# A change to a kernel

A Trainium2 kernel in raw Bass. Each change is traced through the code before it is run; then its result is given, and at the end why.

## The inputs

From the reference program:

~~~python
kernel_name = 'mk_adj_ffn_d2_adj_r2_33fd1d'
~~~

The reference program's inputs, by name, type and shape:

~~~text
x: float32 [128, 64, 128]
adj: float32 [128, 64, 64]
L0_gnn_weight: float32 [128, 128]
L0_gnn_bias: float32 [128]
L0_ffn_ln1_w: float32 [128]
L0_ffn_ln2_w: float32 [128]
L0_ffn_wq: float32 [128, 128]
L0_ffn_wk: float32 [64, 128]
L0_ffn_wv: float32 [64, 128]
L0_ffn_wo: float32 [128, 128]
L0_ffn_router_w: float32 [8, 128]
L0_ffn_w1: float32 [8, 341, 128]
L0_ffn_w2: float32 [8, 128, 341]
L0_ffn_w3: float32 [8, 341, 128]
L1_gnn_weight: float32 [128, 128]
L1_gnn_bias: float32 [128]
L1_ffn_router_w1: float32 [128, 64]
L1_ffn_router_b1: float32 [64]
L1_ffn_router_w2: float32 [64, 6]
L1_ffn_router_b2: float32 [6]
L1_ffn_expert_w1: float32 [6, 128, 128]
L1_ffn_expert_b1: float32 [6, 128]
L1_ffn_expert_w2: float32 [6, 128, 128]
L1_ffn_expert_b2: float32 [6, 128]
L1_ffn_expert_w3: float32 [6, 128, 128]
L1_ffn_expert_b3: float32 [6, 128]
~~~

## The kernel

This version passes the check below. Parts that the changes do not touch are left out, as marked.

~~~python
from contextlib import ExitStack
import numpy as np
import concourse.bass as bass
from concourse import mybir
P = 128
NB, NN, C = 128, 64, 128
TOK = NB * NN
TG = 4
GT = TG * P
NG = TOK // GT
GR = GT // NN
NH, HD = 4, 32
NE0, HID = 8, 341
HIDP = HID + 1
KC = 3
NE1, RH = 6, 64
R = 2 * P
# ... lines 18 to 49 left out
        self.sem, self.names = sem, names.split()
    def at(self, name, g):
        return g * len(self.names) + (self.names.index(name) + 1)
# ... lines 53 to 58 left out
def build(nc, x, adj_t, gnn0_w, gnn0_b, ln1, ln2, wqkv, wo, router0, w13, w2, gnn1_w, gnn1_b,
# ... lines 60 to 63 left out
    V, S, T, G = nc.vector, nc.scalar, nc.tensor, nc.gpsimd
# ... lines 65 to 68 left out
    gates_dram = [nc.dram_tensor(f"gates_dram{i}", (NE1, GT), f32, kind="Internal").ap() for i in range(2)]
# ... lines 70 to 73 left out
    with ExitStack() as whole:
# ... lines 75 to 78 left out
        sb, sem = sb_in(whole), sem_in(whole)
        all_banks = whole.enter_context(nc.psum_tensor("banks", [P, 8 * 512], f32))
        banks = [all_banks[:, i * 512:(i + 1) * 512] for i in range(8)]
# ... lines 82 to 99 left out
        rr2, deg_raw, deg_out, flat_last = sb("rr2", [P, NG * TG]), sb("deg_raw", [16, GT]), sem("deg_out"), sem("flat_last")
        REST14 = (4, 2, 5, 1, 7)
        with ExitStack() as ctx:
            sb, sem = sb_in(ctx), sem_in(ctx)
            gw, gb, wo_sb, wo_n = sb("gw", [P, C]), sb("gb", [P, C]), sb("wo_sb", [P, C + NE0]), sb("wo_n", [P, C])
# ... lines 105 to 109 left out
            xn, tT, yn, yT, junk = (sb(n, [P, TG, C]) for n in ("xn", "tT", "yn", "yT", "junk"))
            adjt = [sb(f"adjt{i}", [P, TG, C]) for i in range(2)]
            hp = [sb(f"hp{i}", [P, TG, C]) for i in range(4)]
            hT = sb("hT", [P, GT])
            qk_cos, qk_sin, qk_rot = (sb(n, [P, 2, GT]) for n in ("qk_cos", "qk_sin", "qk_rot"))
# ... lines 115 to 136 left out
            B_GNNT, B_GNN, B_HT, B_V = 3, 2, 2, 3
# ... lines 138 to 151 left out
            in_order("ln_st ln_mv ln_var ln_nm", "mv1 var1 nmr inv ratio", "max sub", "lg top topi topf oh sel rk ohr", "slotf slot dtop", "qks qkc qkr vl", "x1 st1",
                     "pqs pks pq", *"ln_pow xn gnnT tT gnn rstd1 hp hT hTc pk v vd scores exp prT prTc y rden yn yT yTc wo f2 ssq ssv rms flat ssum rank deg".split())
# ... lines 154 to 164 left out
            with nc.Block() as block:
                @block.sync
                def _(sp):
                    def load_x(b):
                        for g in LN[b]:
                            sp.dma_start(base_all[:, g * TG:(g + 1) * TG, :], x[g * GT:(g + 1) * GT, :].rearrange("(t p) c -> p t c", p=P)).then_inc(ld_x[b], 16)
                    def load_adj(g):
# ... lines 172 to 175 left out
                        rows = adj_t[g * GT:(g + 1) * GT, :].rearrange("(t b m) n -> b m t n", b=2, m=NN)
# ... lines 177 to 207 left out
                def _(pool):
# ... lines 209 to 237 left out
                    def rstd1(g):
                        if g is not None:
                            pool.wait_ge(at["var1"], upto("var1", g + 1))
# ... lines 241 to 269 left out
                def _(act):
                    for dst, src in ((gw[:, :], gnn0_w), (gb[:, :], gnn0_b.partition_broadcast(P)), (ln[:, 0:1], ln1), (ln[:, 1:2], ln2)):
# ... lines 272 to 282 left out
                    def tT_(g):
                        if g is not None:
                            act.wait_ge(at["gnnT"], upto("gnnT", g + 1))
                            if exists(g - 1):
                                act.wait_ge(at["gnn"], upto("gnn", g))
                            S.activation(tT[:, :, :], banks[B_GNNT][:, :], ACT.Copy).then_inc(at["tT"], 1)
# ... lines 289 to 372 left out
                def _(dve):
                    def bias_rows():
# ... lines 375 to 379 left out
                        V.tensor_tensor(gb2[NN // 2:, :], gb[NN // 2:NN, :], gb2[NN // 2:, :].bitcast(f32), ALU.subtract).then_inc(dve_w, 1)
# ... lines 381 to 412 left out
                    def x1_(g):
                        if g is not None:
                            dve.wait_ge(at["gnn"], upto("gnn", g + 1))
                            V.tensor_tensor(tiles(base_all, g), banks[B_GNN][:, :].rearrange("p (t c) -> p t c", t=TG), tiles(base_all, g), ALU.add).then_inc(at["x1"], 1)
# ... lines 417 to 428 left out
                    def var1(g):
                        if g is not None:
                            dve.wait_ge(at["mv1"], upto("mv1", g + 1))
                            V.tensor_scalar(var_b[:, g, 0, :], tiles(mv_b, g)[:, :, 1], 1e-5, None, ALU.add)
                            V.tensor_scalar(var_b[:, g, 1, :], tiles(mv_b, g)[:, :, 1], 1.0 + 1e-6, 1e-11, ALU.mult, ALU.add).then_inc(at["var1"], 1)
# ... lines 434 to 467 left out
                    def sub(g):
                        if g is not None:
# ... lines 470 to 472 left out
                            V.tensor_tensor(sc[:, :, :, :].rearrange("p t h s -> p h t s"), scored,
                                            mx[:, :, :].unsqueeze(3).broadcast_to([P, NH, TG, NN]), ALU.subtract).then_inc(at["sub"], 1)
# ... lines 475 to 544 left out
                    def dtop_(g):
                        if g is not None:
                            dve.wait_ge(at["top"], upto("top", g + 1))
                            V.tensor_tensor(tiles(top_all, g), top[g % 2][:, :, :], top[g % 2][:, :, 0:1].broadcast_to([P, TG, 8]), ALU.subtract).then_inc(at["dtop"], 1)
# ... lines 549 to 572 left out
                    def body(g, new):
# ... lines 574 to 577 left out
                        var1(g[2])
# ... lines 579 to 630 left out
                def _(pe):
                    def gnnT(g):
                        if g is not None:
# ... lines 634 to 636 left out
                            elif exists(g - 1):
                                pe.wait_ge(at["tT"], upto("tT", g))
# ... lines 639 to 643 left out
                    def gnn(g):
                        if g is not None:
# ... lines 646 to 652 left out
                            pe.wait_ge(at["tT"], upto("tT", g + 1))
                            T.matmul(banks[B_GNN][:, :], one2[0:NN // 2 + 1, :], gb2[0:NN // 2 + 1, :].unsqueeze(1).broadcast_to([NN // 2 + 1, TG, P]),
                                     start=True, stop=False)
                            for t in range(TG):
                                last = T.matmul(banks[B_GNN][:, t * P:(t + 1) * P], tT[:, t, :], gw[:, :], start=False, stop=t == TG - 1)
                            last.then_inc(at["gnn"], 1)
# ... lines 659 to 690 left out
                    def pks(g):
                        if g is not None:
                            if exists(g + 2):
                                pe.wait_ge(at["tT"], upto("tT", g + 3))
# ... lines 695 to 805 left out
                    def body(g, new):
# ... lines 807 to 813 left out
                        gnn(g[2])
# ... lines 815 to 843 left out
        with ExitStack() as ctx:
# ... lines 845 to 847 left out
            xT_hi, xT_lo = sb("xT_hi", [P, 2, R], f32r), sb("xT_lo", [P, 2, R], f32r)
            w_hi, w_lo = sb("w_hi", [P, 2, 2 * HIDP], f32r), sb("w_lo", [P, 2, 2 * HIDP], f32r)
# ... lines 850 to 857 left out
            gw, gb = sb("gw1", [P, C]), sb("gb1", [P, C])
# ... lines 859 to 868 left out
            gate_now = [sb(f"gate_c{i}", [P, 2 * TG]) for i in range(2)]
            deg = [sb(f"deg{i}", [P, TG]) for i in range(2)]
            f3_hi = [sb(f"f3_hi{i}", [P, GT], f32r) for i in range(2)]
            f3_lo = [sb(f"f3_lo{i}", [P, GT], f32r) for i in range(2)]
            gate_bc = [f2_all[:, i * NE1 * TG:(i + 1) * NE1 * TG, :].rearrange("p (n t) c -> p n (t c)", n=NE1) for i in range(2)]
            ew1 = gate_bc[0][:, :, :].rearrange("p n t -> p (n t)")[:, 0:NE1 * C]
            x2a, x2, xn, xb, tT, f3, ob = (sb(n, [P, TG, C]) for n in ("x2a", "x2", "xn_c", "xb_c", "tT_c", "f3", "ob"))
            xscale = sb("xscale", [P, TG])
            upto = x2[:, :, :].rearrange("p t c -> p (t c)")[:, 0:MB * 8].rearrange("p (j e) -> p j e", e=8)
            work = x2a[:, :, :].rearrange("p t c -> p (t c)")
            below, reached, longer8 = work[:, 0:MB], work[:, MB:3 * MB].rearrange("p (n j) -> p n j", n=2), work[:, 192:320].rearrange("p (n a b) -> p n a b", n=2, a=8)
            passed, longer, order8, hit, hit_no = (work[:, 320 + n * 16:336 + n * 16].rearrange("p (n e) -> p n e", n=2) for n in range(5))
            row_no, n_passed, nth, exp_no, real_no, shift = (work[:, 400 + n * 2:402 + n * 2] for n in range(6))
# ... lines 882 to 890 stand in the diff
            rhT = sb("rhT", [P, GT])
            lg, top, topi = sb("lg_c", [P, TG, 8]), sb("top_c", [P, TG, 8]), sb("topi_c", [P, TG, 8], u32)
            topf, oh, dtop, etop = sb("topf_c", [P, TG, 2]), sb("oh_c", [P, TG, 2, 8]), sb("dtop_c", [P, TG, 8]), sb("etop_c", [P, TG, 8])
            z, zr, pk, dp, ep, e1 = sb("z_c", [P, TG]), sb("zr", [P, TG]), sb("pk", [P, TG, 2]), sb("dp", [P, TG]), sb("ep", [P, TG]), sb("e1", [P, TG])
            rk, ohr, gate = sb("rk", [P, TG, 2]), sb("ohr_c", [P, TG, 2, 8]), sb("gate", [P, TG, 32])
            h1 = [w[:, 1, 0:2, :].rearrange("p c r -> p (c r)") for w in (act1, prod)] + [sb("h1_2", [P, GT])[:, :]]
            h1 = [h1[0], h1[1], h1[2], h1[0], xs[:, 2:4, :, :].rearrange("p u t c -> p (u t c)"), h1[2]]
            h2 = [f[:, :, :].rearrange("p t c -> p (t c)") for f in flat] + [act1[:, 0, 0:2, :].rearrange("p c r -> p (c r)")]
            h2g = [xs[:, 0:2, :, :].rearrange("p u t c -> p (u t c)"), ys[:, :, :, :].rearrange("p u t c -> p (u t c)"),
# ... lines 900 to 907 stand in the diff
            ld_w, ld_adj = sem("ld_w1"), [sem(f"ld_adj_c{i}") for i in range(2)]
            zeroed, prepared = sem("zeroed1"), sem("prepared")
            gathered = [sem(f"gathered{i}") for i in range(2)]
            gates_loaded = [sem(f"gates_loaded{i}") for i in range(2)]
            gates_first = [sem(f"gates_first{i}") for i in range(2)]
            gates_stored, stored = sem("gates_stored"), sem("stored")
            NW = 17
            B_AT, B_GNN, B_F3T, B_RH, B_LOGITS, B_GATET = 2, 6, 5, 2, (7, 2), 0
            B_A, B_B = (5, 7, 5, 3, 4, 7), (5, 0, 1, 6, 0, 3)
            B_C, B_OT = 1, 3
            FIRST_F3 = "rh"
            FIRST_M, LAST_M = 0, "m5"
            DEEP = 6
            EVEN = DEEP + DEEP % 2
            at = signals(sem, "pick held add0 add1 st0 mv0 var0 rstd0 scale xn xb aT tT gnn x3 "
                              "st1 mv1 var1 rstd1 f3 f3T hi lo rh rhr logits "
                              "etop ep gateT gTt gTc eb oTc oT ob")
            per = {n[0].rstrip("012345"): Steps(sem("per_" + n[0]), " ".join(n)) for n in (
                ("a4", "a2", "a1", "a0", "a3", "a5"),
# ... lines 927 to 933 stand in the diff
            def reused(engine, by, n, g):
                if n >= 3:
                    engine.wait_ge(per[by].sem, per[by].at(f"{by}{n - 3}", g))
                elif has(g - 1):
                    engine.wait_ge(per[by].sem, per[by].at(f"{by}{n + 3}", g - 1))
            def quarter(k, u):
                return (k // 4 + 1) * 16 if isinstance(k, int) else (k - u) * 4 + 16
            def half(k, u):
                return (k // 2 + 1) * 16 if isinstance(k, int) else (k - u % 2) * 8 + 16
            def blocks(engine, body, skew):
                for k in range(LEAD):
                    body(k, k % 4)
                with engine.Fori(LEAD // 4, LOOPED // 4) as j:
# ... lines 947 to 952 left out
            def later(g, n):
                return None if isinstance(g, int) and g < n else g
# ... lines 955 to 975 left out
            with nc.Block() as block:
                @block.sync
                def _(sp):
# ... lines 979 to 1014 left out
                    def lda(g, p):
                        if g is not None:
# ... lines 1017 to 1020 left out
                            src = adj_t[bass.ds(g * GT, GT), :].rearrange("(t b m) n -> b m t n", b=2, m=NN)
# ... lines 1022 to 1028 left out
                    def gld(g, p):
                        if g is not None:
                            if has(g - 2):
                                sp.wait_ge(per["m"].sem, per["m"].at(LAST_M, g - 2))
# ... lines 1033 to 1035 left out
                    def store(g):
                        if g is not None:
                            sp.wait_ge(at["ob"], g + 1)
                            sp.dma_start(out[bass.ds(g * GT, GT), :].rearrange("(t p) c -> p t c", p=P), ob[:, :, :]).then_inc(stored, 16)
                    def body(g, p):
                        lda(later(g[0], 2), p[0])
# ... lines 1042 to 1064 left out
                def _(pool):
# ... lines 1066 to 1079 left out
                    def weights():
# ... lines 1081 to 1088 left out
                        for dst, src in ((gw[:, :], gnn1_w), (gb[:, :], gnn1_b.partition_broadcast(P)), (rw1[:, 0:RH], r1_w1), (rw1[:, RH:P], r1_w1),
# ... lines 1090 to 1103 left out
                        for i, n in enumerate(SPLIT):
                            G.tensor_copy(ew2_hi[:, i * C:(i + 1) * C], ew2[:, n * C:(n + 1) * C]).then_inc(prepared, 1)
                        pool.wait_ge(prepared, 4 + len(SPLIT))
                        for i, n in enumerate(SPLIT):
                            w = ew2[:, n * C:(n + 1) * C]
                            G.tensor_tensor(ew2_lo[:, i * C:(i + 1) * C], w, ew2_hi[:, i * C:(i + 1) * C].bitcast(f32), ALU.subtract).then_inc(prepared, 1)
                        for low, w, high in ((ew1_lo, ew1, ew1_hi), (rw1_lo, rw1, rw1_hi), (eb3_s, eb3, eb3_hi)):
                            G.tensor_tensor(low[:, :], w[:, :], high[:, :].bitcast(f32), ALU.subtract).then_inc(prepared, 1)
                        pool.wait_ge(prepared, 7 + 2 * len(SPLIT))
                        G.tensor_copy(eb3_s[0:16, :], eb3_hi[0:16, :].bitcast(f32)).then_inc(prepared, 1)
                        pool.wait_ge(prepared, 8 + 2 * len(SPLIT))
# ... lines 1115 to 1144 left out
                            pool.wait_ge(at["var0"], g + 1)
                            if has(g - 1):
                                pool.wait_ge(at["scale"], g)
                            G.tensor_tensor(rs_a[:, :], var_a[:, :], mhalf[:, 0:TG], ALU.pow).then_inc(at["rstd0"], 1)
                    def rstd1(g):
                        if g is not None:
                            pool.wait_ge(at["var1"], g + 1)
                            if has(g - 1):
                                pool.wait_ge(at["f3"], g)
                            G.tensor_tensor(rs_b[:, :], var_b[:, :], mhalf[:, 0:TG], ALU.pow).then_inc(at["rstd1"], 1)
                    def low(n, g):
                        if g is not None:
                            pool.wait_ge(per["ra"].sem, per["ra"].at(f"ra{n}", g))
# ... lines 1158 to 1165 stand in the diff
                                gt(n, 2, p[0])
                            rstd1(0)
                            for n in range(4, 7):
                                gt(n, 2, p[0])
                            rstd0(1)
                            xb_(1)
                        else:
                            rstd1(g[2])
                            gt(0, g[0], p[0])
                            gt(1, g[0], p[0])
                            xb_(g[1])
                            gt(2, g[0], p[0])
                            rstd0(g[1])
# ... lines 1179 to 1186 left out
                def _(act):
# ... lines 1188 to 1197 left out
                    def weight_hi(k, u):
# ... lines 1199 to 1202 left out
                        S.activation(w_hi[:, u % 2, :], w_raw[:, u, :], ACT.Copy).then_inc(w_hi_done, 1)
                    def block_of(k, u):
# ... lines 1205 to 1207 left out
                        if live(k, 0):
# ... lines 1209 to 1211 left out
                            S.activation(xT_hi[:, u % 2, :], banks[0][:, 0:R], ACT.Copy, scale=ln[:, 1:2]).then_inc(hi_done, 1)
# ... lines 1213 to 1224 left out
                    def ra(n, g):
                        if g is not None:
                            act.wait_ge(per["a"].sem, per["a"].at(f"a{n}", g))
                            if n in (1, 4):
                                if has(g - 1):
                                    act.wait_ge(per["b"].sem, per["b"].at(f"b{n}", g - 1))
                            else:
                                reused(act, "b", n, g)
                            if n in SPLIT:
                                S.activation(h1_hi[n], banks[B_A[n]][:, :], ACT.Relu, bias=eb1[:, n:n + 1])
                            S.activation(h1[n][:, :], banks[B_A[n]][:, :], ACT.Relu, bias=eb1[:, n:n + 1]).then_inc(per["ra"].sem, 1)
                    def rb(n, g):
                        if g is not None:
                            act.wait_ge(per["b"].sem, per["b"].at(f"b{n}", g))
                            reused(act, "m", n, g)
                            S.activation(h2[n % 3][:, :], banks[B_B[n]][:, :], ACT.Relu, bias=eb2[:, n:n + 1]).then_inc(per["rb"].sem, 1)
                    def tT_(g):
                        if g is not None:
                            act.wait_ge(at["aT"], g + 1)
                            if has(g - 1):
                                act.wait_ge(at["gnn"], g)
                            S.activation(tT[:, :, :], banks[B_AT][:, :], ACT.Copy).then_inc(at["tT"], 1)
                    def hi(g, p):
                        if g is not None:
                            act.wait_ge(at["f3T"], g + 1)
                            if has(g - 2):
                                act.wait_ge(per["a"].sem, per["a"].at("a5", g - 2))
# ... lines 1252 to 1270 left out
                    def gTc(g, p):
                        if g is not None:
                            act.wait_ge(at["gateT"], g + 1)
                            if has(g - 2):
                                act.wait_ge(gates_loaded[p], pair(g, p) - 16)
                                act.wait_ge(at["eb"], g - 1)
                            if first(g):
                                act.wait_ge(zeroed, 7)
                            S.activation(gateT[p][:, :], banks[B_GATET][:, 0:P], ACT.Copy).then_inc(at["gTt"], 1)
                            for t in range(TG):
                                last = S.activation(gateS[p][32 * t:32 * t + 24, t * P:(t + 1) * P], banks[B_GATET][32 * t:32 * t + 24, 0:P], ACT.Copy)
                            last.then_inc(at["gTc"], 1)
                    def oTc(g):
                        if g is not None:
                            act.wait_ge(at["eb"], g + 1)
                            if has(g - 1):
                                act.wait_ge(at["oT"], g)
                            S.activation(oT[:, :], banks[B_C][:, :], ACT.Copy).then_inc(at["oTc"], 1)
                    def body(g, p):
# ... lines 1290 to 1297 stand in the diff
                        rb(1, g[1])
                        hi(later(g[0], 1), p[0])
                        ra(5, g[1])
                        rb(2, g[1])
                        rhr(g[0])
                        rb(4, g[1])
                        ra(4, g[0])
                        etop_(g[0])
                        ra(2, g[0])
                        ep_(g[0])
                        rb(3, g[1])
                    blocks(act, block_of, 1)
                    hi(0, 0)
# ... lines 1311 to 1314 left out
                def _(dve):
# ... lines 1316 to 1320 left out
                    def table_of_blocks(step):
                        if step == 0:
# ... lines 1323 to 1331 left out
                            link(V.tensor_tensor(nth[:, :], cst[:, C_POS:C_POS + 2], n_passed[:, :], ALU.subtract))
                            link(V.tensor_tensor(longer[:, :, :], nblk[:, :].unsqueeze(1).broadcast_to([P, 2, 8]),
                                                 row_no[:, :].unsqueeze(2).broadcast_to([P, 2, 8]), ALU.is_gt))
                        elif step == 1:
# ... lines 1336 to 1338 left out
                            link(V.tensor_tensor(order8[:, :, :], order8[:, :, :], nth[:, :].unsqueeze(2).broadcast_to([P, 2, 8]), ALU.subtract))
# ... lines 1340 to 1344 left out
                        elif step == 3:
                            link(V.scalar_tensor_tensor(shift[:, :], row_no[:, :], -float(DUM), nth[:, :], ALU.add, ALU.subtract))
# ... lines 1347 to 1353 left out
                    def x3_tile(t):
# ... lines 1355 to 1358 left out
                        else:
                            dve.wait_ge(at["gnn"], 1)
# ... lines 1361 to 1363 left out
                    def block_of(k, u):
# ... lines 1365 to 1371 left out
                        if live(k, 0):
# ... lines 1373 to 1377 left out
                            if isinstance(k, int) and 0 <= k - AHEAD < TG:
# ... lines 1379 to 1383 left out
                                V.tensor_copy(tT[:, t, :], banks[0][:, R:R + P]).then_inc(tile_tT if t < TG - 1 else at["tT"], 1)
                            if isinstance(k, int) and 0 <= k - AHEAD - 1 < TG:
                                x3_tile(k - AHEAD - 1)
                            V.scalar_tensor_tensor(xT_lo[:, u % 2, :], banks[0][:, 0:R], ln[:, 1:2], xT_hi[:, u % 2, :].bitcast(f32),
                                                   ALU.mult, ALU.subtract).then_inc(lo_done, 1)
                            dve.wait_ge(w_hi_done, k + 1)
                            V.tensor_tensor(w_lo[:, u % 2, :], w_raw[:, u, :], w_hi[:, u % 2, :].bitcast(f32), ALU.subtract).then_inc(w_lo_done, 1)
# ... lines 1391 to 1475 left out
                    def scale(g, p):
                        if g is not None:
                            dve.wait_ge(at["rstd0"], g + 1)
                            V.tensor_copy(deg[p][:, :], deg_all[:, bass.ds(g * TG, TG)])
                            V.tensor_tensor(xscale[:, :], rs_a[:, :], deg_all[:, bass.ds(g * TG, TG)], ALU.mult).then_inc(at["scale"], 1)
                    def xn_(g):
                        if g is not None:
                            dve.wait_ge(at["scale"], g + 1)
                            if has(g - 1):
                                dve.wait_ge(at["aT"], g)
                            for t in range(TG):
                                last = V.tensor_scalar(xn[:, t, :], x2[:, t, :], mv_a[:, t, 0:1], xscale[:, t:t + 1], ALU.subtract, ALU.mult)
# ... lines 1488 to 1496 stand in the diff
                        if g is not None:
                            dve.wait_ge(at["x3"], g + 1)
                            held(1)
                            for t in range(TG):
                                last = V.bn_stats(st_b[:, t, :], stream(g, t))
                            last.then_inc(at["st1"], 1)
                    def mv1(g):
                        if g is not None:
                            dve.wait_ge(at["st1"], g + 1)
                            held(2)
                            for t in range(TG):
                                last = V.bn_aggr(mv_b[:, t, :], st_b[:, t, :])
                            last.then_inc(at["mv1"], 1)
                    def var1(g):
                        if g is not None:
                            dve.wait_ge(at["mv1"], g + 1)
                            if has(g - 1):
                                dve.wait_ge(at["rstd1"], g)
                            V.tensor_scalar(var_b[:, :], mv_b[:, :, 1], 1e-5, None, ALU.add).then_inc(at["var1"], 1)
                    def f3_(g):
                        if g is not None:
# ... lines 1518 to 1520 left out
                            for t in range(TG):
                                last = V.tensor_scalar(f3[:, t, :], stream(g, t), mv_b[:, t, 0:1], rs_b[:, t:t + 1], ALU.subtract, ALU.mult)
                            last.then_inc(at["f3"], 1)
                    def lo(g, p):
                        if g is not None:
                            dve.wait_ge(at["hi"], g + 1)
                            if has(g - 2):
                                dve.wait_ge(per["a"].sem, per["a"].at("a5", g - 2))
                            V.tensor_tensor(f3_lo[p][:, :], banks[B_F3T][:, :], f3_hi[p][:, :].bitcast(f32), ALU.subtract).then_inc(at["lo"], 1)
                    def m(n, g, p):
                        if g is not None:
                            dve.wait_ge(per["rb"].sem, per["rb"].at(f"rb{n}", g))
                            if n == 2:
                                dve.wait_ge(gates_loaded[p], pair(g, p))
                            if n == FIRST_M:
                                dve.wait_ge(gates_first[p], pair(g, p))
                                if first(g):
                                    for j in range(2):
# ... lines 1539 to 1544 stand in the diff
                            for j in range(2):
                                last = V.tensor_tensor(lg[:, j:TG:2, :], banks[B_LOGITS[j]][:, 0:TG * 4].rearrange("p (t e) -> p t e", t=TG // 2),
                                                       rb2[:, :].unsqueeze(1).broadcast_to([P, TG // 2, 8]), ALU.add)
                            last.then_inc(router.sem, 1)
                    def top_(g):
                        if g is not None:
                            dve.wait_ge(router.sem, router.at("lg", g))
                            held(3)
                            for t in range(TG):
                                last = V.max(top[:, t, :], lg[:, t, :])
                            last.then_inc(router.sem, 1)
                    def topi_(g):
                        if g is not None:
# ... lines 1558 to 1571 left out
                    def dtop_(g):
                        if g is not None:
# ... lines 1574 to 1576 left out
                            V.tensor_tensor(dtop[:, :, :], top[:, :, :], top[:, :, 0:1].broadcast_to([P, TG, 8]), ALU.subtract).then_inc(router.sem, 1)
# ... lines 1578 to 1589 left out
                    def dp_(g):
                        if g is not None:
# ... lines 1592 to 1594 left out
                            V.tensor_tensor(dp[:, :], pk[:, :, 1], pk[:, :, 0], ALU.subtract).then_inc(router.sem, 1)
# ... lines 1596 to 1619 left out
                            dve.wait_ge(router.sem, router.at("gate", g))
                            V.tensor_copy(gate[:, :, 0:32].bitcast(f32r).rearrange("p t (k e) -> p t k e", e=8)[:, :, 0:4:2, :],
                                          gate[:, :, 24:32].unsqueeze(2).broadcast_to([P, TG, 2, 8])).then_inc(router.sem, 1)
                    def glo_(g):
                        if g is not None:
                            dve.wait_ge(router.sem, router.at("ghi", g))
                            V.tensor_tensor(gate[:, :, 8:16].bitcast(f32r), gate[:, :, 24:32], gate[:, :, 0:8], ALU.subtract).then_inc(router.sem, 1)
                    def ob_(g):
                        if g is not None:
                            dve.wait_ge(at["oT"], g + 1)
                            if has(g - 1):
                                dve.wait_ge(stored, g * 16)
                            V.tensor_tensor(ob[:, :, :], banks[B_OT][:, :].rearrange("p (t c) -> p t c", t=TG), base_all[:, bass.ds(g * TG, TG), :],
# ... lines 1633 to 1640 stand in the diff
                        ob_(g[4])
                        lo(later(g[2], 1), p[2])
                        st0(later(g[1], 2))
                        mv0(later(g[1], 2))
                        var0(later(g[1], 2))
                        m(0, g[3], p[3])
                        m(1, g[3], p[3])
                        if not opens:
                            scale(later(g[1], 1), p[1])
                        lg_(g[2])
                        top_(g[2])
                        m(2, g[3], p[3])
                        dtop_(g[2])
                        if opens:
                            scale(g[1], p[1])
                        xn_(later(g[1], 1))
                        z_(g[2])
                        zr_(g[2])
                        pk_(g[2])
                        dp_(g[2])
                        topi_(g[2])
                        e1_(g[2])
                        topf_(g[2])
                        rk0(g[2])
                        oh_(g[2])
                        rk1(g[2])
                        ohr_(g[2])
                        m(3, g[3], p[3])
# ... lines 1669 to 1674 stand in the diff
                        m(5, g[3], p[3])
                        mv1(later(g[1], 1))
                    def gates_of_all(step):
                        total, two, share = (oT[:, NS + n * NG * TG:NS + (n + 1) * NG * TG] for n in range(3))
                        if step == 0:
                            V.reduce_sum(total, top_all[:, :, :], AX.X).then_inc(gated, 1)
                            V.tensor_tensor(two, top_all[:, :, 0], top_all[:, :, 1], ALU.add).then_inc(gated, 1)
                        elif step == 1:
                            dve.wait_ge(gated, 2)
                            V.scalar_tensor_tensor(two, total, 1e-9, two, ALU.mult, ALU.add).then_inc(gated, 1)
                            dve.wait_ge(gated, 3)
                            V.reciprocal(share, two).then_inc(gated, 1)
# ... lines 1687 to 1690 left out
                    def ahead(k):
# ... lines 1692 to 1724 left out
                        elif k == LOOPED + 10:
                            st1(0)
                            mv1(0)
                            var1(0)
# ... lines 1729 to 1752 left out
                def _(pe):
# ... lines 1754 to 1756 left out
                    def first_group(t):
# ... lines 1758 to 1763 left out
                        elif t == TG:
                            pe.wait_ge(at["tT"], 1)
                        if 0 <= t < TG:
                            T.matmul(banks[0][:, R:R + P], xn[:, t, :], adjt[0][:, t, :], start=True, stop=True).then_inc(tile_aT if t < TG - 1 else at["aT"], 1)
                        if 1 <= t <= TG:
                            T.matmul(banks[0][:, R + P:R + 2 * P], tT[:, t - 1, :], gw[:, :], start=True, stop=True).then_inc(tile_gnn if t < TG else at["gnn"], 1)
                    def hidden(par, bank, half, n, c):
                        m = widths[c]
                        for q, (ww, xx) in enumerate(((w_hi, xT_hi), (w_hi, xT_lo), (w_lo, xT_hi))):
# ... lines 1773 to 1822 left out
                        if g is not None:
                            pe.wait_ge(ld_adj[p], pair(g, p) * 2)
                            pe.wait_ge(at["xn"], g + 1)
                            if exists(g - 1):
                                pe.wait_ge(router.sem, router.at("lg", g - 1))
                            for t in range(TG):
                                last = T.matmul(banks[B_AT][:, t * P:(t + 1) * P], xn[:, t, :], adjt[p][:, t, :], start=True, stop=True)
                            last.then_inc(at["aT"], 1)
                    def gnn(g):
                        if g is not None:
                            pe.wait_ge(at["tT"], g + 1)
                            if exists(g - 2):
                                pe.wait_ge(per["rb"].sem, per["rb"].at("rb3", g - 2))
# ... lines 1836 to 1843 stand in the diff
                            if exists(g - 1):
                                pe.wait_ge(per["rb"].sem, per["rb"].at("rb0", g - 1))
                            for t in range(TG):
                                last = T.transpose(banks[B_F3T][:, t * P:(t + 1) * P], f3[:, t, :], ident)
                            last.then_inc(at["f3T"], 1)
                    def rh(g, p):
                        if g is not None:
                            if FIRST_F3 == "rh":
                                pe.wait_ge(at["lo"], g + 1)
                            for q, (ww, ff) in enumerate(((rw1_hi, f3_hi), (rw1_hi, f3_lo), (rw1_lo, f3_hi))):
                                last = T.matmul(banks[B_RH][:, :], ww[:, :], ff[p][:, :], start=q == 0, stop=q == 2)
                            last.then_inc(at["rh"], 1)
                    def logits(g):
                        if g is not None:
# ... lines 1858 to 1860 left out
                            if exists(g - 1):
                                pe.wait_ge(per["ra"].sem, per["ra"].at("ra5", g - 1))
# ... lines 1863 to 1866 left out
                    def gateT_(g):
                        if g is not None:
                            pe.wait_ge(router.sem, router.at("glo", g))
                            if exists(g - 1):
                                pe.wait_ge(per["rb"].sem, per["rb"].at("rb4", g - 1))
                            T.transpose(banks[B_GATET][:, 0:P], gate[:, :, :].rearrange("p t e -> p (t e)"), ident).then_inc(at["gateT"], 1)
                    def a(n, g, p):
                        if g is not None:
                            if FIRST_F3 == f"a{n}":
                                pe.wait_ge(at["lo"], g + 1)
                            if n == 0:
                                pe.wait_ge(per["ra"].sem, per["ra"].at("ra2", g))
                            elif n == 1:
                                pe.wait_ge(router.sem, router.at("lg", g))
                            elif n == 3:
                                if exists(g - 1):
                                    pe.wait_ge(per["rb"].sem, per["rb"].at("rb5", g - 1))
                                elif exists(g - 2):
                                    pe.wait_ge(at["ob"], g - 1)
                            elif n == 4:
                                if exists(g - 1):
                                    pe.wait_ge(per["ra"].sem, per["ra"].at("ra4", g - 1))
                            elif n == 5:
                                pe.wait_ge(per["ra"].sem, per["ra"].at("ra1", g))
                            w = slice(n * C, (n + 1) * C)
                            for q, (ww, ff) in enumerate(((ew1_hi, f3_hi), (ew1_hi, f3_lo), (ew1_lo, f3_hi))):
                                last = T.matmul(banks[B_A[n]][:, :], ww[:, w], ff[p][:, :], start=q == 0, stop=q == 2)
                            last.then_inc(per["a"].sem, 1)
                    def b(n, g):
                        if g is not None:
                            pe.wait_ge(per["ra"].sem, per["ra"].at(f"ra{n}", g))
                            if n == 1:
                                pe.wait_ge(at["gTc"], g + 1)
# ... lines 1900 to 1902 left out
                            elif n == 3:
                                if exists(g + 1):
                                    pe.wait_ge(at["x3"], g + 2)
                                elif exists(g - 1):
                                    pe.wait_ge(per["rb"].sem, per["rb"].at("rb3", g - 1))
                            elif n == 4:
                                pe.wait_ge(per["rb"].sem, per["rb"].at("rb1", g))
                            elif n == 5:
                                if exists(g - 1):
                                    pe.wait_ge(at["ob"], g)
                                else:
                                    pe.wait_ge(per["ra"].sem, per["ra"].at("ra3", g))
                            w = ew2[:, n * C:(n + 1) * C]
                            if n in SPLIT:
# ... lines 1917 to 1924 stand in the diff
                    def c(n, g):
                        if g is not None:
                            pe.wait_ge(per["m"].sem, per["m"].at(f"m{n}", g))
                            if n == 0:
                                pe.wait_ge(per["rb"].sem, per["rb"].at("rb2", g))
                            T.matmul(banks[B_C][:, :], ew3[:, n * C:(n + 1) * C], h2g[n % 3][:, :], start=n == 0, stop=False).then_inc(per["c"].sem, 1)
                    def eb(g, p):
                        if g is not None:
                            pe.wait_ge(at["gTc"], g + 1)
                            T.matmul(banks[B_C][:, :], eb3_s[:, :], gateS[p][:, :], start=False, stop=True).then_inc(at["eb"], 1)
                    def oT_(g):
                        if g is not None:
                            pe.wait_ge(at["oTc"], g + 1)
                            if exists(g + 1):
                                pe.wait_ge(per["ra"].sem, per["ra"].at("ra3", g + 1))
                            for t in range(TG):
                                last = T.transpose(banks[B_OT][:, t * P:(t + 1) * P], oT[:, t * P:(t + 1) * P], ident)
                            last.then_inc(at["oT"], 1)
                    def body(g, p):
                        aT(later(g[0], 1), p[0])
                        a(0, g[1], p[1])
                        c(1, g[2])
                        c(2, g[2])
                        gnn(later(g[0], 1))
                        gateT_(g[1])
                        c(3, g[2])
                        b(0, g[1])
                        c(4, g[2])
                        a(3, g[1], p[1])
                        c(5, g[2])
                        a(5, g[1], p[1])
                        eb(g[2], p[2])
                        b(1, g[1])
                        oT_(g[2])
                        f3T(later(g[0], 1))
                        b(2, g[1])
                        b(3, g[1])
                        rh(g[0], p[0])
                        b(4, g[1])
                        a(4, g[0], p[0])
                        logits(g[0])
                        a(2, g[0], p[0])
                        b(5, g[1])
                        c(0, g[1])
                        a(1, g[0], p[0])
                    def block_and_first(k, u):
                        if isinstance(k, int) and k == NBLK + 1:
# ... lines 1972 to 1976 left out
def laid_out(inp):
# ... lines 1978 to 1991 left out
    return dict(
# ... lines 1993 to 2017 left out
~~~

## The check

Each version is built for the chip and then run in the instruction-level simulator with its race detector on. The run must end, and the outputs must be finite and agree with the reference within bounds. A version can fail by a data race, a semaphore race, a deadlock, NaN or inf, wrong values, a read of memory that it has not written, or a refusal by the build. The simulator fills memory that was never written with NaN and refuses most reads of bytes that still belong to an earlier tile.

## Change 1, to the kernel above

~~~diff
--- before.py
+++ after.py
@@ -882,9 +882,10 @@
             entry = work[:, 412:416].rearrange("p (r n) -> p r n", r=2)
             tabled, TABLE = sem("tabled"), 20
             tile_aT, tile_tT, tile_gnn = sem("tile_aT"), sem("tile_tT"), sem("tile_gnn")
+            gnn_tiles = sem("gnn_tiles")
             AHEAD = LOOPED + 5
             DEG_BLOCK, degrees = 8, sem("degrees")
-            SPLIT = (1, 2, 4)
+            SPLIT = (2, 4)
             PREPARED = 8 + TG - 1 + 2 * len(SPLIT)
             st_a, mv_a, var_a, rs_a = sb("st_c", [P, TG, 6]), sb("mv_c", [P, TG, 2]), sb("var_c", [P, TG]), sb("rs_c", [P, TG])
             st_b, mv_b, var_b, rs_b = sb("st_d", [P, TG, 6]), sb("mv_d", [P, TG, 2]), sb("var_d", [P, TG]), sb("rs_d", [P, TG])
@@ -900,8 +901,8 @@
                    prod[:, 0, 0:2, :].rearrange("p c r -> p (c r)")]
             oT = sb("oT", [P, GT])
             ew2_hi, ew2_lo = sb("ew2_hi", [P, len(SPLIT) * C], f32r), sb("ew2_lo", [P, len(SPLIT) * C], f32r)
-            h1_hi = dict(zip(SPLIT, (w_hi[:, 0, 0:GT], w_hi[:, 1, 0:GT], w_lo[:, 0, 0:GT])))
-            h1_lo = dict(zip(SPLIT, (w_lo[:, 1, 0:GT], xT_hi[:, :, :].rearrange("p t r -> p (t r)"), xT_lo[:, :, :].rearrange("p t r -> p (t r)"))))
+            h1_hi = dict(zip(SPLIT, (w_hi[:, 0, 0:GT], w_hi[:, 1, 0:GT])))
+            h1_lo = dict(zip(SPLIT, (w_lo[:, 1, 0:GT], xT_hi[:, :, :].rearrange("p t r -> p (t r)"))))
             gateT = [sb(f"gateT{i}", [P, P]) for i in range(2)]
             gateS = [sb(f"gateS{i}", [P, GT], f32r) for i in range(2)]
             spare, spare2 = sb("spare_c", [P, 1]), sb("spare_d", [P, 8])
@@ -927,7 +928,8 @@
                 ("ra4", "ra2", "ra0", "ra1", "ra3", "ra5"),
                 ("b0", "b1", "b2", "b3", "b4", "b5"),
                 ("rb0", "rb1", "rb2", "rb4", "rb3", "rb5"),
-                ("l2", "l1", "l4"),
+                ("l4",),
+                ("k2",),
                 ("m0", "m1", "m2", "m3", "m4", "m5"),
                 ("c0", "c1", "c2", "c3", "c4", "c5"))}
             router = Steps(sem("router"), "lg top dtop z zr pk dp topi e1 topf rk0 oh rk1 ohr gate ghi glo")
@@ -1158,8 +1160,6 @@
                             G.tensor_tensor(h1_lo[n], h1[n], h1_hi[n].bitcast(f32), ALU.subtract).then_inc(per["l"].sem, 1)
                     def body(g, p):
                         gt(7, g[1], p[1])
-                        low(2, g[3])
-                        low(1, g[3])
                         low(4, g[3])
                         if isinstance(g[0], int) and g[0] == 2:
                             for n in range(4):
@@ -1290,8 +1290,8 @@
                         tT_(later(g[0], 1))
                         ra(0, g[1])
                         rb(5, g[2])
+                        gTc(g[1], p[1])
                         ra(1, g[1])
-                        gTc(g[1], p[1])
                         rb(0, g[1])
                         ra(3, g[1])
                         oTc(g[2])
@@ -1488,9 +1488,12 @@
                             last.then_inc(at["xn"], 1)
                     def x3(g, p):
                         if g is not None:
-                            dve.wait_ge(at["gnn"], g + 1)
                             dve.wait_ge(at["xb"], g + 1)
                             for t in range(TG):
+                                if t < TG - 1:
+                                    dve.wait_ge(gnn_tiles, g * (TG - 1) + t + 2 - TG)
+                                else:
+                                    dve.wait_ge(at["gnn"], g + 1)
                                 last = V.scalar_tensor_tensor(stream(g, t), banks[B_GNN][:, t * P:(t + 1) * P], deg[p][:, t:t + 1], xb[:, t, :], ALU.mult, ALU.add)
                             last.then_inc(at["x3"], 1)
                     def st1(g):
@@ -1539,6 +1542,10 @@
                                         dve.wait_ge(st[j], half(NBLK - 1 - j, 0))
                             reused(dve, "c", n, g)
                             V.tensor_tensor(h2g[n % 3][:, :], h2[n % 3][:, :], gate_bc[p][:, n, :], ALU.mult).then_inc(per["m"].sem, 1)
+                    def low(n, g):
+                        if g is not None:
+                            dve.wait_ge(per["ra"].sem, per["ra"].at(f"ra{n}", g))
+                            V.tensor_tensor(h1_lo[n], h1[n], h1_hi[n].bitcast(f32), ALU.subtract).then_inc(per["k"].sem, 1)
                     def lg_(g):
                         if g is not None:
                             dve.wait_ge(at["logits"], g + 1)
@@ -1633,8 +1640,8 @@
                                             ALU.add).then_inc(at["ob"], 1)
                     def body(g, p):
                         opens = isinstance(g[2], int) and g[2] == 0
+                        var1(later(g[2], 1))
                         pick(later(g[0], 3), p[0])
-                        var1(later(g[2], 1))
                         add0(later(g[1], 2), p[1])
                         f3_(later(g[2], 1))
                         add1(later(g[1], 2), p[1])
@@ -1669,6 +1676,7 @@
                         gate_(g[2])
                         ghi_(g[2])
                         glo_(g[2])
+                        low(2, g[2])
                         x3(later(g[1], 1), p[1])
                         m(4, g[3], p[3])
                         st1(later(g[1], 1))
@@ -1836,8 +1844,7 @@
                             elif exists(g - 1):
                                 pe.wait_ge(at["x3"], g)
                             for t in range(TG):
-                                last = T.matmul(banks[B_GNN][:, t * P:(t + 1) * P], tT[:, t, :], gw[:, :], start=True, stop=True)
-                            last.then_inc(at["gnn"], 1)
+                                T.matmul(banks[B_GNN][:, t * P:(t + 1) * P], tT[:, t, :], gw[:, :], start=True, stop=True).then_inc(gnn_tiles if t < TG - 1 else at["gnn"], 1)
                     def f3T(g):
                         if g is not None:
                             pe.wait_ge(at["f3"], g + 1)
@@ -1917,8 +1924,8 @@
                                 w_high = ew2_hi[:, SPLIT.index(n) * C:(SPLIT.index(n) + 1) * C]
                                 T.matmul(banks[B_B[n]][:, :], w_high, h1_hi[n], start=True, stop=False)
                                 T.matmul(banks[B_B[n]][:, :], ew2_lo[:, SPLIT.index(n) * C:(SPLIT.index(n) + 1) * C], h1_hi[n], start=False, stop=False)
-                                low = per["l"]
-                                pe.wait_ge(low.sem, low.at(f"l{n}", g))
+                                low, key = (per["l"], f"l{n}") if n in (4,) else (per["k"], f"k{n}")
+                                pe.wait_ge(low.sem, low.at(key, g))
                                 T.matmul(banks[B_B[n]][:, :], w_high, h1_lo[n], start=False, stop=True).then_inc(per["b"].sem, 1)
                             else:
                                 T.matmul(banks[B_B[n]][:, :], w, h1[n][:, :], start=True, stop=True).then_inc(per["b"].sem, 1)
~~~

### Trace

1. Hunks, in order.
- New semaphore `gnn_tiles`; `SPLIT` goes from (1, 2, 4) to (2, 4), which changes `PREPARED` and the widths of `ew2_hi` and `ew2_lo`.
- `h1_hi`, `h1_lo`: two entries each. n=2 gets `w_hi[:, 0]` and `w_lo[:, 1]`; n=4 gets `w_hi[:, 1]` and `xT_hi`.
- `per`: `"l"` keeps only `l4`; new `"k"` holds `k2`.
- Pool `body`: `low(2, ...)` and `low(1, ...)` are removed.
- ScalarE `body`: `gTc` moves ahead of `ra(1)`; banks `B_GATET` = 0 and `B_A[1]` = 7.
- VectorE `x3`: one wait per tile, on `gnn_tiles` or `at["gnn"]`; bank `B_GNN` = 6.
- New VectorE `low`, which increments `per["k"]`.
- VectorE `body`: `var1` moves ahead of `pick`; `low(2, g[2])` is added after `glo_`.
- TensorE `gnn`: each matmul increments a semaphore.
- TensorE `b`: n=2 waits on `per["k"]`, n=4 on `per["l"]`.

2. Counts of `prepared`. Pool writes `4 + len(SPLIT)`, `7 + 2 * len(SPLIT)` and `8 + 2 * len(SPLIT)`: these were 7, 13, 14 and become 6, 11, 12. The two loops over `SPLIT` each lose one increment, so 6 follows the copies and 6 + 2 + 3 = 11 follows the subtractions. `PREPARED` = 8 + 3 + 4 = 15, down from 17 by the same two. The counts stay consistent.

3. Keys of `per`. The key is `n[0].rstrip("012345")`, so `"l4"` gives `"l"` and `"k2"` gives `"k"`. With one name, `at` returns `g * 1 + 1`. Pool `low(4, g)` increments `per["l"]` once per group and `b(4, g)` waits for g+1. VectorE `low(2, g)` increments `per["k"]` once per group and `b(2, g)` waits for g+1. Each semaphore has one producer.

4. Expert 1 without a split. `ra(1)` skips the `if n in SPLIT` activation, and `b(1)` takes the `else` matmul on `w = ew2[:, C:2C]` and `h1[1]`, behind `pe.wait_ge(per["ra"].sem, ... "ra1")`. Both operands are plain fp32 in SBUF, written into bank `B_B[1]` = 0 with `start=True, stop=True`. The removed Pool `low(1)` took with it a wait on `ra1` and the increment `l1`; `b(1)` was the printed consumer of `l1`. The rewrite of `h1[1]` is guarded by `act.wait_ge(per["b"].sem, ... "b1", g - 1)`, which remains.

5. New `low(2, g)` on VectorE. Who writes its inputs? `ra(2, g)` writes `h1_hi[2]` and then `h1[2]`, the second activation carrying the increment of `per["ra"]`; `low` waits for `ra2`. All three operands are SBUF, 128 by 512, starting at partition 0, so both inputs start in one quadrant. The output `w_lo[:, 1, 0:GT]` is read by the third matmul of `b(2, g)` after `k2`. Can `low(2, g+1)` overwrite it early? It waits `ra2(g+1)`, whose `reused(act, "b", 2, g+1)` waits for `b5(g)`, value 6g+6, beyond `b2(g)` = 6g+3. That wait closes it. Its neighbours, `glo_` on `gate` and `x3` on `stream`, share no bytes with it. The block-phase writes to `w_lo` come earlier on the same VectorE queue; their readers lie in lines left out.

6. A cycle from the new positions? `low(2, G)` needs `ra2(G)`, which needs `a(2, G)`, issued one TensorE body before the body holding `b(2, G)`. In that later body TensorE runs `gateT_(G)` behind `glo(G)`, which VectorE issues just before `low(2, G)`. So `k2` arrives without needing anything after `b(2, G)`. On ScalarE, `gTc(G)` waits `at["gateT"]` ≥ G+1; `gateT_` needs `rb4(G-1)` from the previous ScalarE body and `glo(G)`. On TensorE, `aT`, `a(0)`, `c(1)`, `c(2)` and `gnn` stand before `gateT_(G)`, and no printed wait among them names `ra1(G)`; the first waiter on `ra1` is `a(5)`, later in the body. The order of `per["ra"]` increments is unchanged. `gTc` also waits on `gates_loaded` and `at["eb"]` for group G-2, both older. No cycle shows in the printed lines. `pick` and `held` are left out, so the swap of `var1` and `pick` cannot be traced beyond `var1`'s own waits on `mv1` and `rstd1`, which are unchanged.

7. Values of `gnn_tiles`. Group 0 goes through `first_group`, which increments `tile_gnn`; `gnn(later(g[0], 1))` starts at g=1. Each call adds 3. With TG = 4 the wait is 3g + t − 2.
- g=1: t=0,1,2 wait for 1, 2, 3; the increments reach 1, 2, 3.
- g=8: waits 22, 23, 24; the count before this group is 21.
- g=15 (NG = 8192/512 = 16): waits 43, 44, 45.
- t=3 waits `at["gnn"]` ≥ g+1: `first_group` gave 1, and each `gnn` adds 1.

The Trainium skill, page "TensorE: Matmul & The Clock Gate", states that matmuls start and end in program order, so each value names one matmul. The arithmetic is right and one engine produces every increment.

8. What the earlier wait lets overlap. Bank 6 holds 512 fp32 columns. Matmul t writes `banks[B_GNN][:, t * P:(t + 1) * P]`, all 128 partitions, so all four quadrants. For g=1, matmul 0 completes and `gnn_tiles` = 1. VectorE, once `at["xb"]` ≥ 2, issues `V.scalar_tensor_tensor(stream(g, t), banks[B_GNN][:, 0:128], ...)`. Is that read ordered against matmuls 1, 2 and 3, which write columns 128 to 511 of bank 6? TensorE has no wait inside the `for t` loop. VectorE has waited only for value 1. `xb` is a Pool step, and no printed line ties it to the `gnn` matmuls. Could an earlier VectorE wait cover them? TensorE's order is `aT, a(0), c(1), c(2), gnn, gateT_`. The printed VectorE waits before `x3` are these: `m(3)` waits `rb3` and `c0` of the older group, both from the previous bodies; `low(2)` waits `ra2`, also from the previous body; `xn_` waits `aT` of the previous group; the router steps wait on VectorE's own semaphore. None follows `gnn` in TensorE order. Some router-step waits are left out; `gateT_` itself waits for `glo`, so they cannot rest on `gateT_` or anything after it. The old single wait `dve.wait_ge(at["gnn"], g + 1)` was the line that ordered the pair, and it now guards only t=3.

9. Do disjoint columns make this legal? The Trainium skill, page "PSUM — Partial Sum Buffer", states that two engines on one bank and quadrant collide even at different addresses, that colliding readers get wrong data, and that guards go by bank and quadrant. So the read of tile 0 conflicts with the writes of tiles 1 to 3, tile 1 with writes 2 and 3, and tile 2 with write 3. This recurs for g = 1 to 15.

10. Reuse of bank 6. `b(3, g)` waits `at["x3"]` ≥ g+2, raised by the last `x3` instruction, and `gnn` still waits on `rb3(g-2)`. These are untouched.

11. Weighing. Steps 2 to 7 close on printed lines, apart from the `pick` swap. Steps 8 and 9 leave a TensorE write and a VectorE read of bank 6 with no semaphore between them, first at g=1. The missing order holds on every schedule, even where timing hides the overlap, so it ranks above the wrong values a collision could cause. The forecast is a data race, reported as a PSUM bank conflict between `gnn` and `x3`.

Verdict before the run: it fails with a data race (chance of passing: 10 in 100).

### Result

The version failed with a data race.

~~~text
PsumBankConflict: PSUM bank conflict (core 0): DVE READ(banks) and the earlier PE WRITE(banks) both use PSUM bank 6, partitions 0-31, and nothing orders them: the earlier instruction is PE instruction #3449 and engine DVE is only synchronized with PE instructions through #3446.
Prior Instruction I-11172 :  PE Matmult out=[dt.float32@banks_set+3456:[[4096, 128], [1, 128]]] in=[dt.float32@gw1_set:[[128, 128], [1, 128]], dt.float32@tT_c_set+384:[[512, 128], [1, 128]]] start_tensor_calc=True stop_tensor_calc=True tile_size=(128, 128) tile_position=(0, 0)  update:S[gnn]++1
Current Instruction I-8148 : DVE TensorScalarPtr wait:S[gnn_tiles]>=1 out=[dt.float32@base_all_set+512:[[8192, 128], [1, 128]]] in=[dt.float32@banks_set+3072:[[4096, 128], [1, 128]], dt.float32@deg1_set:[[4, 128], [1, 1]], dt.float32@xb_c_set:[[512, 128], [1, 128]]] op0=AluOpType.mult reverse0=False op1=AluOpType.add reverse1=False apply_transpose=False is_tensor_scalar_addr=False is_scalar_tensor_tensor=True is_tensor_tensor_scan=False negate_second_output=False 
~~~

## Trying a fix

Steps 8 and 9 found it: I-8148, tile 0 of `x3`, waits only `gnn_tiles` ≥ 1, so DVE is synchronized through PE #3446, while #3449, I-11172, writes tile 3 of bank 6. Only `at["gnn"]` before the first read covers every write; the per-tile increments then lose their use.

~~~diff
--- before.py
+++ after.py
@@ -883,5 +883,4 @@
             tabled, TABLE = sem("tabled"), 20
             tile_aT, tile_tT, tile_gnn = sem("tile_aT"), sem("tile_tT"), sem("tile_gnn")
-            gnn_tiles = sem("gnn_tiles")
             AHEAD = LOOPED + 5
             DEG_BLOCK, degrees = 8, sem("degrees")
@@ -1489,10 +1488,7 @@
                     def x3(g, p):
                         if g is not None:
+                            dve.wait_ge(at["gnn"], g + 1)
                             dve.wait_ge(at["xb"], g + 1)
                             for t in range(TG):
-                                if t < TG - 1:
-                                    dve.wait_ge(gnn_tiles, g * (TG - 1) + t + 2 - TG)
-                                else:
-                                    dve.wait_ge(at["gnn"], g + 1)
                                 last = V.scalar_tensor_tensor(stream(g, t), banks[B_GNN][:, t * P:(t + 1) * P], deg[p][:, t:t + 1], xb[:, t, :], ALU.mult, ALU.add)
                             last.then_inc(at["x3"], 1)
@@ -1845,5 +1841,6 @@
                                 pe.wait_ge(at["x3"], g)
                             for t in range(TG):
-                                T.matmul(banks[B_GNN][:, t * P:(t + 1) * P], tT[:, t, :], gw[:, :], start=True, stop=True).then_inc(gnn_tiles if t < TG - 1 else at["gnn"], 1)
+                                last = T.matmul(banks[B_GNN][:, t * P:(t + 1) * P], tT[:, t, :], gw[:, :], start=True, stop=True)
+                            last.then_inc(at["gnn"], 1)
                     def f3T(g):
                         if g is not None:
~~~

`at["gnn"]` ≥ g+1 follows the fourth matmul, so all four reads of bank 6 come after all four writes; its counts do not change. The new `low(2)`, the smaller `SPLIT`, the moved `gTc` and the moved `var1` stay. A second fault could have been hidden there, most likely an order that the removed Pool waits on `ra1` and `ra2` supplied to lines left out. The printed waits close, so a pass is likelier. Chance of passing: 80 in 100.

The patched version passed the check.

The run confirms that the restored wait cures the fault in the simulator (the patched version was not run on a chip). Given up is the overlap of early `x3` tiles with later `gnn` matmuls. "Only `at["gnn"]`" is too strong: a signal from a later TensorE instruction, such as `at["gateT"]`, would cover the writes too. The forecast's hidden fault guessed at left-out lines; none showed.

## Why change 1 failed

The deciding rule is that of the Trainium skill, page "PSUM — Partial Sum Buffer": two engines on one bank and quadrant must be ordered even at disjoint columns. Before the change, one wait on `at["gnn"]`, raised by the fourth matmul, stood ahead of all four reads. A chip would be harmed wherever the two overlap in time: the page reports `PSUM_COLLISION` and mostly wrong data for the reader (this kernel on a chip: not run).

The trace in hindsight. Step 8 decided it, with the rule in step 9. One clause of step 8 is false: not every router step waits on VectorE's own semaphore, since `lg_` waits on `at["logits"]`, the signal of TensorE's `logits` step. The list of printed waits there also omits others, such as `ob_` on `at["oT"]` and `lo` on `at["hi"]`. The conclusion stands, because the message shows that no wait, printed or left out, ordered the pair. The counts 22 to 24, 43 to 45 and `PREPARED` = 15 recount true. Steps 5, 6 and 8 rested partly on left-out lines. So step 11 says too much where it excepts only the `pick` swap: step 5 had also left open the block-phase readers of `w_lo`, which are not printed. The patched version keeps the swap of `var1` and `pick` that step 6 could not trace, and it passed in the simulator.

To carry over. When one wait on a group of matmuls is split into per-tile waits, check whether the tiles share a PSUM bank and quadrant. If they do, each read by another engine and each matmul into that bank and quadrant must be ordered one way or the other, whatever the columns. Where the matmuls run on with no wait between them, as here, the first read must follow the last of them.
